# A change to a kernel

A Trainium2 kernel in raw Bass. Each change is traced through the code before it is run; then its result is given, and at the end why.

## The inputs

From the reference program:

~~~python
kernel_name = 'mk_perceiver_d1_seqx_r8_b7f3fa'
~~~

The reference program's inputs, by name, type and shape:

~~~text
x: float32 [16, 64, 128]
ctx_1024: float32 [16, 1601, 128]
L0_xattn_Wq: float32 [128, 128]
L0_xattn_bq: float32 [128]
L0_xattn_Wk: float32 [128, 128]
L0_xattn_bk: float32 [128]
L0_xattn_Wv: float32 [128, 128]
L0_xattn_bv: float32 [128]
L0_xattn_Wo: float32 [128, 128]
L0_xattn_bo: float32 [128]
L0_attn_ln1_w: float32 [128]
L0_attn_ln1_b: float32 [128]
L0_attn_ln2_w: float32 [128]
L0_attn_ln2_b: float32 [128]
L0_attn_in_proj_w: float32 [644, 128]
L0_attn_conv_w: float32 [384, 4]
L0_attn_conv_b: float32 [384]
L0_attn_dt_bias: float32 [4]
L0_attn_A_log: float32 [4]
L0_attn_D_param: float32 [4]
L0_attn_norm_w: float32 [256]
L0_attn_out_proj_w: float32 [128, 256]
L0_attn_fc_w: float32 [512, 128]
L0_attn_fc_b: float32 [512]
L0_attn_proj_w: float32 [128, 512]
L0_attn_proj_b: float32 [128]
L0_ffn_centroid: float32 [8, 128]
L0_ffn_Wg: float32 [8, 128, 342]
L0_ffn_bg: float32 [8, 342]
L0_ffn_W1: float32 [8, 128, 342]
L0_ffn_b1: float32 [8, 342]
L0_ffn_W2: float32 [8, 342, 128]
L0_ffn_b2: float32 [8, 128]
~~~

## The kernel

This version passes the check below. Parts that the changes do not touch are left out, as marked.

~~~python
from contextlib import ExitStack
import concourse.bass as bass
from concourse import mybir
ALU = mybir.AluOpType
ACT = mybir.ActivationFunctionType
AX = mybir.AxisListType
F32 = mybir.dt.float32
BF16 = mybir.dt.bfloat16
P = 128
B, LQ, LK = 16, 64, 1601
H, HD = 16, 8
T = B * LQ
NT = T // P
EPS = 1e-5
G = 4
GH = H // G
PAIR = 2 * HD
TERM = 3 * PAIR
HALVES = (0, 64)
NK = (LK + P - 1) // P
CH = 401
LKP = NK * P
LKS = 1632
VW, VH = GH * HD + 2, GH - 1
# ... lines 25 to 31 stand in the diff
K2_UNITS = (7, 10)
V_BK, V_BQ, V_LN1W, V_LN1B, V_LN2W, V_LN2B = 0, 1, 5, 6, 7, 8
V_CW, V_CB, V_D, V_NW, V_FCB = 9, 21, 24, 26, 28
V_BQL = 32
NV = 36
R_BV, R_BO, R_PB, R_ALOG, R_DTB = 0, 128, 256, 384, 388
NR = 392
MH = 4
E, NH, HT = 8, 3, 114
# ... lines 41 to 55 left out
def tail_at(i, k):
    at = NK * (i - B + 2) + k - TAIL
    found = [("w", p, 0) for p in range(3) if at == 5 * p + 5]
    found += [("s", p, 0) for p in range(3) if at == 5 * p]
    return found + [("o", p, 0) for p in range(3) if at == 5 * p + 4]
TOKENS = (0, P, 512, T)
# ... lines 62 to 88 left out
EMPTIED = {what: emptied(what) for what in ring_order()}
HOLDERS = ring_order()
def attention(nc, A, keep):
    with ExitStack() as ctx:
        def sb(name, shape, dt=F32):
            return ctx.enter_context(nc.sbuf_tensor(name, shape, dt))
# ... lines 95 to 173 left out
        s_laid = sem("s_laid")
# ... lines 175 to 181 left out
        def is_empty(e, what):
            act_did, count = EMPTIED[what]
            e.wait_ge(s_by_act if act_did else s_by_dve, count)
# ... lines 185 to 195 left out
        def _(sp):
# ... lines 197 to 201 left out
            def load_later():
# ... lines 203 to 205 left out
                sp.dma_start(keep.rows[:], A["rows"].to_broadcast([P, NR])).then_inc(s_later, 16)
# ... lines 207 to 212 left out
            def load(i, b):
# ... lines 214 to 217 left out
                for r in range(4):
                    at_step(i, C_STEP + r)
                    rows = slice(32 * r, 32 * r + 32)
                    sp.dma_start(ctx_in[rows, b % 2, :], A["ctx"][rows, b, :]).then_inc(s_ctx[b % 2], 16)
            def stack(i, b):
# ... lines 223 to 229 left out
                for t in range(2):
                    if t:
                        at_step(i, H_STEP)
                    for half in HALVES:
                        at = half + PAIR * t
                        sp.dma_start(k_stack[at:at + PAIR, n, :, :], k_hi[half:half + 64, :]).then_inc(done, 16)
# ... lines 236 to 240 left out
                for half in HALVES:
                    at = half + PAIR * 2
                    sp.dma_start(k_stack[at:at + PAIR, n, :, :], k_lo[half:half + 64, :]).then_inc(done, 16)
# ... lines 244 to 257 left out
            for i in range(-2, B):
# ... lines 259 to 266 left out
                if i == B - 4:
                    load_experts(0)
                    load_experts(1)
                    sp.dma_start(sel_in, A["sel"].rearrange("k h c -> k (h c)")).then_inc(s_selin, 16)
# ... lines 271 to 277 left out
        def _(pool):
# ... lines 279 to 281 left out
            pool.tensor_tensor(wkv_hi[:], wkv[:], one[:].unsqueeze(2).to_broadcast([P, 2, P]),
                               ALU.mult).then_inc(s_wsplit, 1)
            pool.wait_ge(s_wsplit, 1)
            pool.tensor_tensor(wkv_lo[:], wkv[:], wkv_hi[:], ALU.subtract).then_inc(s_wsplit, 1)
            def split(b):
# ... lines 287 to 290 left out
                pool.tensor_tensor(ctx_hi[:, n, 0:LK], ctx_in[:, n, :], one[:].to_broadcast([P, LK]),
                                   ALU.mult).then_inc(s_splithi, 1)
# ... lines 293 to 295 left out
            def split_keys(b):
                is_empty(pool, ("k", b, 1))
                pool.wait_ge(*stacks_of(b - 1))
                pool.tensor_tensor(k_hi[:, 0:LK], k_full[:, 0:LK], one[:].to_broadcast([P, LK]),
                                   ALU.mult).then_inc(s_khi, 1)
                pool.wait_ge(s_khi, b)
                pool.tensor_tensor(k_lo[:, 0:LK], k_full[:, 0:LK], k_hi[:, 0:LK], ALU.subtract).then_inc(s_klo, 1)
            def lay_queries(b):
# ... lines 304 to 307 left out
                for r in range(2):
                    pool.tensor_scalar(q_cur[:, b % NQ, :, r, :], q_terms[:, :, LQ * b:LQ * b + LQ],
                                       keep.marks[:, r:r + 1], None, ALU.mult).then_inc(s_qcur, 1)
# ... lines 311 to 325 left out
            def split_experts(m):
                pool.wait_ge(s_stage[m % 2], 16 * (m // 2 + 1))
                got = ctx_in[:, m % 2, 0:4 * NH * HT]
                hi = keep.w_hi[:, 2 * m:2 * m + 2].rearrange("p e g c -> p (e g c)")
                lo = keep.w_lo[:, 2 * m:2 * m + 2].rearrange("p e g c -> p (e g c)")
                pool.tensor_tensor(hi, got, one[:].to_broadcast([P, 4 * NH * HT]), ALU.mult).then_inc(s_expert, 1)
                pool.wait_ge(s_expert, 2 * m + 1)
                pool.tensor_tensor(lo, got, hi, ALU.subtract).then_inc(s_expert, 1)
            split_experts(0)
            split_experts(1)
            pool.wait_ge(s_later, 7 * 16)
# ... lines 337 to 343 stand in the diff
            pool.wait_ge(s_selin, 16)
            pool.tensor_copy(keep.sel[:].rearrange("k h c -> k (h c)"), sel_in).then_inc(s_laid, 1)
            pool.tensor_copy(keep.ident_bf[:], keep.ident[:]).then_inc(s_laid, 1)
            split_experts(2)
            split_experts(3)
        @block.tensor
        def _(pe):
            def product3(out, lhs_hi, lhs_lo, rhs_hi, rhs_lo):
# ... lines 352 to 354 left out
            def turn_x(part):
                w, first = half_free(pe, ("x", part, 0)), TOKENS[part]
                for t in range(first // P, TOKENS[part + 1] // P):
                    pe.wait_ge(s_xn, t + 1)
                    last = pe.transpose(wide[:, w, t * P - first:t * P - first + P], xn[:, t, :], keep.ident[:])
                last.then_inc(s_wide, 1)
            def queries(part, pair):
                w, toks = half_free(pe, ("q", part, pair)), slice(TOKENS[part], TOKENS[part + 1])
                is_empty(pe, ("x", part, 0))
                for j in range(2 if part else G):
                    at = 512 * j if part else P * j
                    last = pe.matmul(wide[:, w, at:at + toks.stop - toks.start], wq[:, 2 * pair + j, :],
                                     xnT[:, toks], start=True, stop=True)
                last.then_inc(s_wide, 1)
            def keys(b, half):
# ... lines 370 to 374 left out
                for c in range(2):
                    at = CH * (2 * half + c)
                    last = product3(wide[:, w, 512 * c:512 * c + CH], wkv_hi[:, 0, :], wkv_lo[:, 0, :],
                                    ctx_hi[:, n, at:at + CH], ctx_lo[:, n, at:at + CH])
                last.then_inc(s_wide, 1)
            def vals(b, half):
                n, w = b % 2, half_free(pe, ("v", b, half))
                for k in range(7 * half, 7 + 6 * half):
                    at = P * (k - 7 * half)
                    ks = slice(k * P, k * P + P)
                    last = product3(wide[:, w, at:at + P], ctx_hi[:, n, ks], ctx_lo[:, n, ks],
                                    wkv_hi[:, 1, :], wkv_lo[:, 1, :])
                last.then_inc(s_wide, 1)
            def maxima(b, u):
# ... lines 389 to 393 left out
                at = min(CH * part, LK - CH)
# ... lines 395 to 403 left out
            def turn_sums(p):
                w = half_free(pe, ("s", p, 0))
                pe.wait_ge(s_sums, 4 * p + 4)
                for t in range(2):
                    for j in range(GH):
                        at = P * (GH * t + j)
# ... lines 410 to 509 left out
        def _(act):
# ... lines 511 to 513 left out
            for half, there in enumerate((s_head, s_ctx[0])):
                ks = slice(2 * CH * half, min(2 * CH * half + 2 * CH, LK))
                act.wait_ge(there, 16)
                nc.scalar.copy(ctx_hi[:, 0, ks], ctx_in[:, 0, ks]).then_inc(s_first, 1)
            def first_keys(half):
                w = filled(act, ("k", 0, half))
                nc.scalar.activation(k_hi[:, 2 * CH * half:2 * CH * half + 2 * CH].rearrange("p (c k) -> p c k", c=2),
                                     wide[:, w, :].rearrange("p (c k) -> p c k", c=2)[:, :, 0:CH], ACT.Identity,
                                     bias=keep.vecs[:, V_BK:V_BK + 1]).then_inc(s_khi0, 1)
            def normalise(t):
                nc.scalar.activation(xn[:, t, :], keep.x[:, t, :], ACT.Identity, bias=shift_x[:, t:t + 1],
                                     scale=rstd[:, t:t + 1]).then_inc(s_xn, 1)
            def turned(part):
                w, toks = filled(act, ("x", part, 0)), slice(TOKENS[part], TOKENS[part + 1])
                nc.scalar.copy(xnT[:, toks], wide[:, w, 0:toks.stop - toks.start]).then_inc(s_by_act, 1)
            def query_high(part, pair):
# ... lines 530 to 533 left out
                for j in range(2 if part else G):
                    g, at = 2 * pair + j, 512 * j if part else P * j
                    last = nc.scalar.activation(q_high[:, n % 2, at:at + m], wide[:, w, at:at + m], ACT.Identity,
                                                bias=keep.vecs[:, V_BQL + g:V_BQL + g + 1],
                                                scale=keep.marks[:, M_LOW:M_LOW + 1])
# ... lines 539 to 543 left out
            nc.scalar.activation(rstd[:], rstd[:], ACT.Sqrt).then_inc(s_sqrt, 1)
# ... lines 545 to 556 left out
            def keys_out(b, half):
# ... lines 558 to 561 left out
                nc.scalar.activation(k_full[:, 2 * CH * half:2 * CH * half + 2 * CH].rearrange(
                    "p (c k) -> p c k", c=2), src, ACT.Identity,
                    bias=keep.vecs[:, V_BK:V_BK + 1]).then_inc(s_by_act, 1)
# ... lines 565 to 571 left out
            def sums_out(b):
                act.wait_ge(s_pv, NK * (b + 1))
                nc.scalar.copy(keep.sums[:, :, b * LQ:b * LQ + LQ],
                               sums[:, 0:GH * LQ].rearrange("p (j q) -> p j q", j=GH)).then_inc(s_sums, 1)
# ... lines 576 to 586 left out
            for i in range(B):
                for k in range(NK):
                    m, step = keys_of(k), NK * i + k
                    for p in range(2):
# ... lines 591 to 593 left out
                        nc.scalar.activation(
                            probs[0:m, step % NPROB, :].rearrange("r (g p c) -> r p g c", g=G, p=2)[:, p],
                            score[0:m, (2 * step + p) % NSCORE, :].rearrange("r (g c) -> r g c", g=G), ACT.Exp,
                            scale=HD ** -0.5).then_inc(s_exp, 1)
# ... lines 598 to 603 left out
        def _(dve):
            dve.memset(values[:].rearrange("p n k (g c) -> p (n k g) c", c=VW)[:, :, 0:VW:VW - 1],
                       1.0).then_inc(s_init, 1)
            for buf in (ctx_hi, ctx_lo):
                dve.memset(buf[:, :, LK:LKP], 0.0).then_inc(s_init, 1)
            for buf in (k_hi, k_lo):
                dve.memset(buf[:, LK:LKS], 0.0).then_inc(s_init, 1)
# ... lines 611 to 624 left out
            dve.tensor_scalar(rstd[:], mean_var[:, :, 1], EPS, None, ALU.add).then_inc(s_stat, 1)
# ... lines 626 to 628 left out
            dve.scalar_tensor_tensor(out=shift_x[:], in0=mean_var[:, :, 0], scalar=-1.0, in1=rstd[:],
                                     op0=ALU.mult, op1=ALU.mult).then_inc(s_norm, 1)
            dve.wait_ge(s_const, 16 * 5)
            dve.wait_ge(s_init, 6)
            for half in range(2):
# ... lines 634 to 636 left out
                dve.scalar_tensor_tensor(
# ... lines 638 to 640 left out
                    op0=ALU.add, op1=ALU.subtract).then_inc(s_klo0, 1)
                dve.wait_ge(s_klo0, half + 1)
                dve.sem_inc(s_by_dve, 1)
            for n, (_, part, pair) in enumerate(Q_ORDER):
                w, toks = filled(dve, ("q", part, pair)), slice(TOKENS[part], TOKENS[part + 1])
                dve.wait_ge(s_qhigh, n + 1)
                for j in range(2 if part else G):
                    g, at, m = 2 * pair + j, 512 * j if part else P * j, toks.stop - toks.start
# ... lines 649 to 673 left out
            def shifts(b):
# ... lines 675 to 679 left out
                dve.scalar_tensor_tensor(out=shift[:, :], in0=shift_hi[:, :],
                                         scalar=keep.marks[0:16, M_SIGN:M_SIGN + 1], in1=wide[0:16, w, 0:P],
                                         op0=ALU.mult, op1=ALU.add).then_inc(s_shift, 1)
# ... lines 683 to 685 left out
            def count(ins):
                small[0] += 1
                ins.then_inc(s_small, 1)
            def settle():
                dve.wait_ge(s_small, small[0])
            def divide(p):
# ... lines 692 to 702 left out
                for j in range(GH):
                    at = 1 + HD * j - 2 * (j // VH)
# ... lines 705 to 708 left out
                dve.tensor_tensor(o_tok[:, both, :], o_tok[:, both, :],
                                  keep.rows[:, R_BV:R_BV + P].unsqueeze(1).to_broadcast([P, 2, P]),
                                  ALU.add).then_inc(s_otok, 1)
# ... lines 712 to 770 left out
def mamba_mlp(nc, A, keep):
    with ExitStack() as ctx:
        def sb(name, shape, dt=F32):
            return ctx.enter_context(nc.sbuf_tensor(name, shape, dt))
# ... lines 775 to 778 left out
        rows, vecs, ident = keep.rows, keep.vecs, keep.ident
# ... lines 780 to 789 left out
        xbc = sb("xbc", [P, 4, T])
        zg = sb("zg", [P, 2, T])
        dt_x = sb("dt_x", [P, NT, MH])
        dt_a = sb("dt_a", [P, NT, MH])
        dt_e = sb("dt_e", [P, NT, MH])
        dt_u = sb("dt_u", [P, NT, MH])
        dt_l = sb("dt_l", [P, NT, MH])
        dt_m = sb("dt_m", [P, NT, MH])
        dt = sb("dt", [P, NT, MH])
        decay = sb("decay", [P, NT, MH])
        a_exp = sb("a_exp", [P, MH])
        sel, ident_bf, delta, wout_n = keep.sel, keep.ident_bf, keep.delta, keep.wout
# ... lines 802 to 810 stand in the diff
        ones = sb("ones", [P, 1])
        dtx = keep.sums[:, 0:2, :].rearrange("p c (t k) -> p (c t) k", k=2 * P)
        y_sq = keep.sums[:, 2:4, :]
        hid = conv
# ... lines 815 to 821 stand in the diff
        def tok(t):
            return slice(t * P, t * P + P)
        def half(h):
            return slice(512 * h, 512 * h + 512)
        def bank(n):
            return ps[:, n // 2, half(n % 2)] if n < 6 else pt[:, n - 6, :]
        MM_BANK = ((2, 3, 4), (5, 0, 1))
        Z_BANK = ((4, 7), (6, 5))
# ... lines 830 to 835 stand in the diff
            sp.dma_start(keep.bgu[:], A["bgu"]).then_inc(s["w"], 16)
            sp.dma_start(keep.b2[:], A["b2"]).then_inc(s["w"], 16)
            sp.dma_start(keep.cent[:], A["cent"]).then_inc(s["w"], 16)
            sp.wait_ge(s["w"], 64)
        @block.gpsimd
        def _(pool):
            for t in range(NT):
# ... lines 843 to 859 stand in the diff
                for k in range(2):
                    for j in range(GH):
                        last = pe.transpose(bank(2 + k)[:, tok(j)], keep.sums[:, j, tok(6 + k)], ident[:])
                last.then_inc(s["turn"], 1)
            def turn_tokens():
                pe.wait_ge(s["o"], 1)
                for k in range(2):
                    last = pe.transpose(bank(6)[:, tok(k)], o_tok[:, k, :], ident[:])
                last.then_inc(s["ot"], 1)
            def project_tokens():
                pe.wait_ge(s["otc"], 1)
                for k in range(2):
                    last = pe.matmul(bank(7)[:, tok(k)], oT[:, k, :], keep.wo[:], start=True, stop=True)
                last.then_inc(s["att"], 1)
            def turn_v(n, h, b):
                for t in range(4 * h, 4 * h + 4):
                    pe.wait_ge(s["ln"], n * NT + t + 1)
                    last = pe.transpose(bank(b)[:, tok(t % 4)], v[:, t, :], ident[:])
                last.then_inc(s["vt"], 1)
            def project_x(h, c):
                pe.matmul(bank(MM_BANK[h][c]), keep.win[:, 256 + P * c:256 + P * c + P], vT[:, half(h)],
# ... lines 881 to 891 left out
            for t in range(NT):
                last = pe.matmul(bank(6)[:, MH * t:MH * t + MH], vT[:, tok(t)], keep.win[:, 640:644],
# ... lines 894 to 897 left out
            for h in range(2):
                for c in range(2):
                    if c == 0:
                        pe.wait_ge(*((s["conv"], 3), (s["dts"], 2))[h])
                    elif h:
                        pe.wait_ge(s["conv"], 4)
                    pe.matmul(bank(Z_BANK[h][c]), keep.win[:, P * c:P * c + P], vT[:, half(h)],
                              start=True, stop=True).then_inc(s["zin"], 1)
            def spread(c):
                if c == 1:
                    pe.wait_ge(s["conv"], 6)
                if c >= 2:
# ... lines 910 to 917 stand in the diff
                    pe.wait_ge(s["dtx"], t - 1)
                for c in range(2):
                    last = pe.transpose(pt[:, t % 2, P * c:P * c + P], xbc[:, c, tok(t)], ident[:])
                last.then_inc(s["xt"], 1)
            pe.wait_ge(s["dp"], 3)
            for t in range(NT):
                last = pe.matmul(ps[0:3 * MH, 1, tok(t)], decay_parts[:, t, :], ident_bf[:], start=True, stop=True)
            last.then_inc(s["dpt"], 1)
            pe.wait_ge(s["dpc"], 1)
            spread(0)
# ... lines 928 to 935 stand in the diff
            spread(1)
            pe.wait_ge(s["zsil"], 4)
            turn_x(0)
            turn_x(1)
            spread(2)
            overlap(1)
# ... lines 942 to 958 stand in the diff
                pe.wait_ge(s["yc"], 2 * h + 2)
                for t in range(4 * h, 4 * h + 4):
# ... lines 961 to 969 stand in the diff
                pe.wait_ge(s["vtc"], 3 + h)
                for c in range(4):
                    if h == 0 and c == 3:
                        turn_v(1, 1, 1)
                    pe.matmul(bank(FC_BANK[h][c]), keep.wfc[:, P * c:P * c + P], vT[:, half(h)],
                              start=True, stop=True).then_inc(s["fc"], 1)
            for h in range(2):
                pe.wait_ge(s["gelu"], 4 * h + 4)
                for t in range(4):
                    for c in range(4):
                        last = pe.matmul(bank(FC_BANK[h][t])[:, 0:P], hid[:, c, tok(4 * h + t)], keep.wproj[:, c, :],
# ... lines 981 to 983 left out
            pe.wait_ge(s["cen"], 2)
            pe.wait_ge(s["vtc"], 5)
            pe.matmul(bank(2)[:, 0:E], keep.ones[:], keep.cent_sq[:], start=True, stop=True)
            for t in range(4):
                last = pe.matmul(bank(2)[:, E * t + E:E * t + 2 * E], keep.tT[:, tok(t)], keep.cent[:],
                                 start=True, stop=True)
            last.then_inc(s["dots"], 1)
            turn_v(2, 1, TURN_BANK[1])
        @block.scalar
        def _(act):
            def root(n, buf):
                if n > 1:
                    act.wait_ge(s["var"], n - 1)
                nc.scalar.activation(buf, buf, ACT.Sqrt).then_inc(s["sq"], 1)
            def turned(n, h, w, b):
                act.wait_ge(s["vt"], 2 * n + h + 1)
                nc.scalar.activation(vT[:, half(h)], bank(h), ACT.Identity, bias=vecs[:, b:b + 1],
                                     scale=vecs[:, w:w + 1]).then_inc(s["vtc"], 1)
            def last_tap(h, c):
                act.wait_ge(s["mm"], 3 * h + c + 1)
                nc.scalar.activation(conv[:, c, half(h)], bank(MM_BANK[h][c]), ACT.Identity,
                                     bias=vecs[:, V_CB + c:V_CB + c + 1],
                                     scale=vecs[:, V_CW + 4 * c + 3:V_CW + 4 * c + 4]).then_inc(s["tap"], 1)
            root(1, rstd12[:, :, 0:4])
            turned(0, 0, V_LN1W, V_LN1B)
            act.wait_ge(s["ot"], 1)
            nc.scalar.copy(oT[:].rearrange("p t c -> p (t c)"), bank(6)[:, 0:2 * P]).then_inc(s["otc"], 1)
# ... lines 1011 to 1013 left out
            turned(0, 1, V_LN1W, V_LN1B)
            def conv_silu(h):
                for c in range(4):
                    act.wait_ge(s["conv"], 3 * h + min(c, 2) + 1)
                    m, src = (P, conv[:, c, half(h)]) if c < 2 else (64, conv[64 * (c - 2):64 * (c - 1), 2, half(h)])
                    nc.scalar.activation(xbc[0:m, c, half(h)], src, ACT.Silu).then_inc(s["silu"], 1)
            def gate_silu(h):
                for c in range(2):
                    act.wait_ge(s["zin"], 2 * h + c + 1)
                    nc.scalar.activation(zg[:, c, half(h)], bank(Z_BANK[h][c]), ACT.Silu).then_inc(s["zsil"], 1)
            act.wait_ge(s["dts"], 4)
            nc.scalar.activation(dt_e[:], dt_a[:], ACT.Exp).then_inc(s["dte"], 1)
            nc.scalar.activation(a_exp[:], rows[:, R_ALOG:R_ALOG + MH], ACT.Exp).then_inc(s["dte"], 1)
            last_tap(0, 2)
            last_tap(1, 0)
            act.wait_ge(s["dts"], 5)
            nc.scalar.activation(dt_l[:], dt_u[:], ACT.Ln).then_inc(s["dte"], 1)
# ... lines 1031 to 1041 stand in the diff
                    conv_silu(1)
# ... lines 1043 to 1049 stand in the diff
                    nc.scalar.square(y_sq[:, c, half(h)], y[:, c, half(h)]).then_inc(s["ysq"], 1)
            for h in range(2):
                act.wait_ge(s["r"], 2 * h + 2)
                nc.scalar.activation(rms[:, 4 * h:4 * h + 4], rms[:, 4 * h:4 * h + 4], ACT.Sqrt).then_inc(s["rq"], 1)
# ... lines 1054 to 1062 stand in the diff
            for h in range(2):
                root(5 + h, rstd[:, 4 * h:4 * h + 4])
                if h == 0:
                    act.wait_ge(s["vt"], 5)
                    nc.scalar.copy(keep.tT[:, half(0)], bank(TURN_BANK[0])).then_inc(s["vtc"], 1)
            act.wait_ge(s["vt"], 6)
            nc.scalar.copy(keep.tT[:, half(1)], bank(TURN_BANK[1])).then_inc(s["vtc"], 1)
        @block.vector
        def _(dve):
            st = [0]
            def count(ins):
                st[0] += 1
                ins.then_inc(s["st"], 1)
            def settle():
                dve.wait_ge(s["st"], st[0])
            def one_by_one(*steps):
                for ins in steps:
                    count(ins())
                    settle()
            def moments(src, h, ahead=None):
                for t in range(4 * h, 4 * h + 4):
                    if ahead:
                        ahead(t)
                    count(dve.bn_stats(stats[:, t, :], src[:, t, :]))
                settle()
                for t in range(4 * h, 4 * h + 4):
                    count(dve.bn_aggr(mean_var[:, t, :], stats[:, t, :]))
                settle()
            def norm_request(src, h, ahead=None):
                moments(src, h, ahead)
                r = rstd[:, 4 * h:4 * h + 4]
                one_by_one(lambda: dve.tensor_scalar(r, mean_var[:, 4 * h:4 * h + 4, 1], EPS, None, ALU.add))
                dve.reciprocal(r, r).then_inc(s["var"], 1)
            def norm_apply(src, h, n, scales):
                dve.wait_ge(s["sq"], n)
                for t in range(4 * h, 4 * h + 4):
                    dve.tensor_scalar(v[:, t, :], src[:, t, :], mean_var[:, t, 0:1], scales[:, t:t + 1],
                                      ALU.subtract, ALU.mult).then_inc(s["ln"], 1)
            dve.memset(ones[:], 1.0).then_inc(s["ones"], 1)
            def divide_last():
# ... lines 1103 to 1105 left out
                raw = ps[:, 1, :].rearrange("p (t j g c) -> p t g j c", t=2, j=GH, g=G)
                count(dve.reciprocal(r[:, :, :, 0:VH], raw[:, :, :, 0:VH, 0]))
                count(dve.reciprocal(r[:, :, :, VH], raw[:, :, :, VH, 31]))
                settle()
                for j in range(GH):
                    at = 1 + HD * j - 2 * (j // VH)
                    count(dve.tensor_tensor(o[:, :, :, j, :], raw[:, :, :, j, at:at + HD],
                                            r[:, :, :, j].unsqueeze(3).to_broadcast([P, 2, G, HD]), ALU.mult))
                settle()
                dve.tensor_tensor(o_tok[:], o_tok[:],
                                  rows[:, R_BV:R_BV + P].unsqueeze(1).to_broadcast([P, 2, P]),
                                  ALU.add).then_inc(s["o"], 1)
            def residual_last():
                dve.wait_ge(s["att"], 1)
                dve.tensor_tensor(x1[:, 6:8, :], x1[:, 6:8, :],
                                  bank(7)[:, 0:2 * P].rearrange("p (t c) -> p t c", t=2), ALU.add).then_inc(s["x1"], 1)
            def second_moments():
# ... lines 1123 to 1135 left out
                dve.tensor_tensor(both, w, a, ALU.mult).then_inc(s["var"], 1)
# ... lines 1137 to 1141 left out
            def convolve(h, c):
                dve.wait_ge(s["tap"], 3 * h + c + 1)
# ... lines 1144 to 1146 left out
                for k in range(1, 4):
                    settle()
                    ins = dve.scalar_tensor_tensor(out=dst[:, :, k:], in0=src[:, :, 0:LQ - k],
                                                   scalar=cw[:, 3 - k:4 - k], in1=dst[:, :, k:],
                                                   op0=ALU.mult, op1=ALU.add)
                    if k < 3:
                        count(ins)
# ... lines 1154 to 1156 left out
            def step(ins):
                n[0] += 1
                ins.then_inc(s["dts"], 1)
                dve.wait_ge(s["dts"], n[0])
            def per_head(ap):
                return ap.unsqueeze(1).to_broadcast([P, NT, MH])
# ... lines 1163 to 1165 left out
            step(dve.tensor_tensor(dt_x[:], bank(6)[:, 0:MH * NT].rearrange("p (t h) -> p t h", h=MH),
                                   per_head(rows[:, R_DTB:R_DTB + MH]), ALU.add))
            step(dve.tensor_scalar(dt_a[:], dt_x[:], -1.0, None, ALU.mult))
# ... lines 1169 to 1172 left out
            step(dve.tensor_scalar(dt_u[:], dt_e[:], 1.0, None, ALU.add))
            step(dve.tensor_scalar(dt_a[:], dt_u[:], -1.0, None, ALU.add))
            step(dve.tensor_scalar(dt_m[:], dt_a[:], 0.0, None, ALU.is_equal))
            step(dve.tensor_tensor(dt_a[:], dt_a[:], dt_m[:], ALU.add))
            step(dve.reciprocal(dt_a[:], dt_a[:]))
            step(dve.tensor_tensor(dt_a[:], dt_a[:], dt_e[:], ALU.mult))
            convolve(1, 0)
            dve.wait_ge(s["dte"], 3)
            step(dve.tensor_tensor(dt_m[:], dt_m[:], dt_l[:], ALU.add))
            step(dve.tensor_tensor(dt_m[:], dt_m[:], dt_a[:], ALU.mult))
            step(dve.tensor_tensor(dt[:], dt[:], dt_m[:], ALU.add))
            step(dve.tensor_tensor(decay[:], dt[:], per_head(a_exp[:, 0:MH]), ALU.mult))
            assert n[0] == DT_LAST - 1
            convolve(1, 1)
            dve.wait_ge(s["dts"], DT_LAST)
            rest = decay
            for part in range(3):
                to = decay_parts[:, :, MH * part:MH * part + MH]
                if part < 2:
                    count(dve.tensor_copy(to, rest[:]))
                    settle()
                    dve.tensor_tensor(decay_rest[:], rest[:], to, ALU.subtract).then_inc(s["dp"], 1)
                    dve.wait_ge(s["dp"], part + 1)
                    rest = decay_rest
                else:
# ... lines 1198 to 1204 stand in the diff
                if c % 2 == 0:
                    dve.wait_ge(s["cb"], c // 2 + 1)
                if c == 0:
# ... lines 1208 to 1216 stand in the diff
                                      pt[:, t % 2, 0:2 * P].rearrange("p (h c) -> p h c", h=MH),
                                      dt[:, t, :].unsqueeze(2).to_broadcast([P, MH, 64]),
                                      ALU.mult).then_inc(s["dtx"], 1)
            dve.wait_ge(s["zsil"], 4)
# ... lines 1221 to 1232 stand in the diff
                dve.wait_ge(s["out"], h + 1)
                dve.tensor_scalar(rms[:, tiles], bank(6 + h)[:, tiles], 1.0 / 256, EPS,
                                  ALU.mult, ALU.add).then_inc(s["r"], 1)
                dve.wait_ge(s["r"], 2 * h + 1)
                dve.reciprocal(rms[:, tiles], rms[:, tiles]).then_inc(s["r"], 1)
                if h:
                    norm_apply(y1, 0, 3, rstd)
                dve.wait_ge(s["rq"], h + 1)
                for t in range(4 * h, 4 * h + 4):
                    dve.scalar_tensor_tensor(out=y1[:, t, :], in0=ps[:, CB_SLOT, tok(t)], scalar=rms[:, t:t + 1],
                                             in1=u[:, t, :], op0=ALU.mult, op1=ALU.add).then_inc(s["y1"], 1)
                dve.wait_ge(s["y1"], 4 * h + 4)
                norm_request(y1, h)
            norm_apply(y1, 1, 4, rstd)
            one_by_one(lambda: dve.tensor_tensor(keep.x[:], x1[:], y1[:], ALU.add),
                       lambda: dve.tensor_tensor(keep.x[:], keep.x[:], rows[:, R_PB:R_PB + P].unsqueeze(
                           1).to_broadcast([P, NT, P]), ALU.add))
            for h in range(2):
                def add(t):
                    dve.wait_ge(s["pr"], t + 1)
                    one_by_one(lambda: dve.tensor_tensor(keep.x[:, t, :], keep.x[:, t, :],
                                                         bank(FC_BANK[h][t % 4])[:, 0:P], ALU.add))
                norm_request(keep.x, h, add)
                norm_apply(keep.x, h, 5 + h, rstd)
            dve.wait_ge(s["dots"], 1)
            count(dve.tensor_copy(keep.dots[:], bank(2)[:, 0:5 * E]))
            one_by_one(lambda: dve.tensor_tensor(keep.norms[:], rstd[:], rstd[:], ALU.mult),
                       lambda: dve.scalar_tensor_tensor(out=keep.norms[:], in0=mean_var[:, :, 1], scalar=float(P),
                                                        in1=keep.norms[:], op0=ALU.mult, op1=ALU.mult))
            dve.wait_ge(s["vtc"], 5)
            dve.tensor_copy(keep.t_hi[:, half(0)], keep.tT[:, half(0)]).then_inc(s["tsp"], 1)
            dve.wait_ge(s["tsp"], 1)
            dve.tensor_tensor(keep.t_lo[:, half(0)], keep.tT[:, half(0)], keep.t_hi[:, half(0)],
                              ALU.subtract).then_inc(s["tsp"], 1)
def experts(nc, A, keep, out):
    with ExitStack() as ctx:
        def sb(name, shape, dt=F32):
            return ctx.enter_context(nc.sbuf_tensor(name, shape, dt))
# ... lines 1271 to 1274 left out
        tT, ident = keep.tT, keep.ident
# ... lines 1276 to 1298 left out
        def tok(t):
            return slice(t * P, t * P + P)
# ... lines 1301 to 1330 left out
        def _(pe):
            def route(step):
# ... lines 1333 to 1337 left out
                if step == 3:
                    pe.wait_ge(s["sel"], 1)
# ... lines 1340 to 1377 left out
        def _(act):
            def route(step):
                if step == 0:
                    act.wait_ge(s["top"], NT + 1)
                    nc.scalar.activation(far[:], far[:], ACT.Sqrt).then_inc(s["te"], 1)
                if step == 1:
                    act.wait_ge(s["rt"], 5)
                    nc.scalar.activation(gap[:], gap[:], ACT.Tanh, scale=0.5).then_inc(s["te"], 1)
# ... lines 1386 to 1390 left out
            def gates(e, h, par, between):
# ... lines 1392 to 1395 left out
                for n in range(NH):
# ... lines 1397 to 1399 left out
                    nc.scalar.activation(gate[:, w, :], gu[0:HT, w, 0, :], ACT.Silu,
                                         bias=gate_bias[:, par, n:n + 1]).then_inc(s["gate"], 1)
            per_expert(act, gates, lambda e, h, part: None, route)
        @block.vector
        def _(dve):
# ... lines 1405 to 1417 left out
            def route(part):
                if part == 0:
                    for h in range(2):
                        if h:
                            dve.wait_ge(s["nrm"], 1)
                        dots = small[:, 0, 0:4 * E] if h else keep.dots[:, E:5 * E]
# ... lines 1424 to 1438 left out
                if part == 4:
                    dve.wait_ge(s["b2"], 1)
                    dve.wait_ge(s["acc"], 2 * E)
                    dve.tensor_tensor(acc[:], acc[:], small[:].rearrange("p h (t c) -> p (h t) c", c=P),
                                      ALU.add).then_inc(s["sel"], 1)
                    dve.wait_ge(s["sel"], 2)
# ... lines 1445 to 1449 left out
                step(dve.tensor_scalar(wts[:, :, 0], gap[:], -0.5, 0.5, ALU.mult, ALU.add))
                step(dve.tensor_scalar(wts[:, :, 1], gap[:], 0.5, 0.5, ALU.mult, ALU.add))
                for k, to in ((0, pick), (1, we)):
                    step(dve.tensor_tensor(to[:], per_expert_of(keep.iota[:].unsqueeze(1)),
                                           per_expert_of(top_f[:, :, k:k + 1]), ALU.is_equal))
                    step(dve.tensor_tensor(to[:], to[:], per_expert_of(wts[:, :, k:k + 1]), ALU.mult))
                dve.tensor_tensor(we[:], we[:], pick[:], ALU.add).then_inc(s["sel"], 1)
                dve.wait_ge(s["sel"], 1)
            def weigh(e, h, part):
# ... lines 1459 to 1461 left out
                for t in range(4):
                    k = 4 * h + t
                    last = dve.scalar_tensor_tensor(
                        out=acc[:, k, :], in0=down[:, h, P * t:P * t + P],
                        scalar=we[:, k, bass.ds(e, 1)], in1=acc[:, k, :], op0=ALU.mult, op1=ALU.add)
                last.then_inc(s["acc"], 1)
            def hidden(e, h, par, between):
                for n in range(NH):
                    w = (3 * h + n) % 2
                    dve.wait_ge(s["gate"], e * 6 + (3 * h + n + 1))
                    dve.scalar_tensor_tensor(
                        out=hid[:, h, n, :], in0=gu[0:HT, w, 1, :],
                        scalar=bgu[:, bass.ds(e, 1), 1, n:n + 1].rearrange("p e c -> p (e c)"),
                        in1=gate[:, w, :], op0=ALU.add, op1=ALU.mult).then_inc(s["hid"], 1)
                if between:
                    between(1)
            per_expert(dve, hidden, weigh, route)
class Keep:
    pass
def program(nc, A, out):
    with ExitStack() as ctx:
        def sb(name, shape, dt=F32):
            return ctx.enter_context(nc.sbuf_tensor("keep_" + name, shape, dt))
# ... lines 1485 to 1491 stand in the diff
        keep.sums = sb("sums", [P, GH, T])
        keep.wo = sb("wo", [P, P])
        keep.win = sb("win", [P, 644])
        keep.wout = sb("wout", [P, 2, P])
        keep.wfc = sb("wfc", [P, 4 * P])
# ... lines 1497 to 1503 stand in the diff
        keep.mean_var = sb("mean_var", [P, NT, 2])
        keep.rstd12 = sb("rstd12", [P, 2, NT])
        keep.var12 = sb("var12", [P, NT])
        attention(nc, A, keep)
        keep.tT = sb("tT", [P, T])
        keep.bgu = sb("bgu", [HT, E, 2, NH])
        keep.b2 = sb("b2", [E, P])
        keep.cent = sb("cent", [P, E])
        keep.cent_sq = sb("cent_sq", [P, E])
        keep.ones = sb("ones", [P, P])
        keep.norms = sb("norms", [P, NT])
        keep.dots = sb("dots", [P, 5 * E])
        keep.t_hi = sb("t_hi", [P, T], BF16)
        keep.t_lo = sb("t_lo", [P, T], BF16)
        keep.w2 = sb("w2", [HT, E, NH, P])
        mamba_mlp(nc, A, keep)
        experts(nc, A, keep, out)
def lay_out(a):
    import numpy as np
    f = np.float32
    g = {k.replace("L0_", ""): np.asarray(v) for k, v in a.items()}
    wq = np.zeros((P, G, 2, 4, 2, HD), f)
# ... lines 1526 to 1536 stand in the diff
    def cols(v):
        return v.reshape(-1, P).T
    conv = g["attn_conv_w"].reshape(3, P, 4).transpose(1, 0, 2).reshape(P, 12)
    vecs = np.concatenate([
        cols(bk.reshape(-1)), bq.reshape(P, G), cols(g["attn_ln1_w"]), cols(g["attn_ln1_b"]),
        cols(g["attn_ln2_w"]), cols(g["attn_ln2_b"]), conv, cols(g["attn_conv_b"]),
        cols(np.repeat(g["attn_D_param"], 64)), cols(g["attn_norm_w"]), cols(g["attn_fc_b"]),
        np.where(marks[:, M_LOW:M_LOW + 1] > 0, bq.reshape(P, G), 0).astype(f)], 1)
    rows = np.concatenate([g["xattn_bv"], g["xattn_bo"], g["attn_proj_b"], g["attn_A_log"],
                           g["attn_dt_bias"]])[None]
    c = np.ascontiguousarray
    return {
        "x": c(g["x"].reshape(T, P)),
        "ctx": c(g["ctx_1024"].transpose(2, 0, 1)),
        "ident": np.eye(P, dtype=f),
        "nident": -np.eye(P, dtype=f),
        "marks": marks,
        "vecs": c(vecs),
        "iota": np.tile(np.arange(E, dtype=f), (P, 1)),
        "sel": c(np.broadcast_to(np.tile(np.eye(MH, dtype=f), (3, 1))[:, :, None], (3 * MH, MH, P))),
        "rows": c(rows),
        "wkv": c(np.stack([wk.reshape(P, P), g["xattn_Wv"].T], 1)),
        "wq": wq.reshape(P, G, P),
        "wo": c(g["xattn_Wo"].T),
        "win": c(g["attn_in_proj_w"].T),
        "wout": c(g["attn_out_proj_w"].T.reshape(2, P, P).transpose(1, 0, 2)),
        "wfc": c(g["attn_fc_w"].T),
        "wproj": c(g["attn_proj_w"].T.reshape(4, P, P).transpose(1, 0, 2)),
        "cent": c(g["ffn_centroid"].T),
        "wgu": c(np.stack([g["ffn_Wg"], g["ffn_W1"]], 0).transpose(2, 1, 0, 3)),
        "bgu": c(np.stack([g["ffn_bg"], g["ffn_b1"]], 0).reshape(2, E, NH, HT).transpose(3, 1, 0, 2)),
        "w2": c(g["ffn_W2"].reshape(E, NH, HT, P).transpose(2, 0, 1, 3)),
        "b2": c(g["ffn_b2"]),
    }
def kernel(**inputs):
    import numpy as np
# ... lines 1573 to 1581 left out
    return np.asarray(r.results[0]["out_0"]).reshape(B, LQ, P)
~~~

## The check

Each version is built for the chip and then run in the instruction-level simulator with its race detector on. The run must end, and the outputs must be finite and agree with the reference within bounds. A version can fail by a data race, a semaphore race, a deadlock, NaN or inf, wrong values, a read of memory that it has not written, or a refusal by the build. The simulator fills memory that was never written with NaN and refuses most reads of bytes that still belong to an earlier tile.

## Change 1, to the kernel above

~~~diff
--- before.py
+++ after.py
@@ -25,7 +25,7 @@
 NPROB, NSCORE, NSLOT, NQ = 4, 3, 3, 4
 PREFETCH = 3
 LEAD = 5
-M_LOW, M_SIGN = 2, 3
+M_LOW, M_SIGN, M_FIRST = 2, 3, 4
 V_STEPS, K_STEPS = (2, 5), (6, 8)
 H_STEP, L_STEP, C_STEP = 1, 3, 5
 TAIL = 10
@@ -337,7 +337,11 @@
             pool.wait_ge(s_xn, NT)
             pool.tensor_tensor(keep.x[:], keep.x[:], keep.rows[:, R_BO:R_BO + P].unsqueeze(1).to_broadcast(
                 [P, NT, P]), ALU.add).then_inc(s_xbias, 1)
-            pool.tensor_copy(keep.delta[:], keep.ident[:].unsqueeze(1).to_broadcast([P, 8, P])).then_inc(s_laid, 1)
+            pool.tensor_tensor(keep.delta[:], keep.ident[:, 0:LQ].unsqueeze(1).to_broadcast([P, 8, LQ]),
+                               keep.ident[:, LQ:P].unsqueeze(1).to_broadcast([P, 8, LQ]), ALU.add).then_inc(s_laid, 1)
+            for c in range(2):
+                pool.tensor_scalar(keep.skip[:, c, :], keep.ident[:], keep.vecs[:, V_D + c:V_D + c + 1], None,
+                                   ALU.mult).then_inc(s_laid, 1)
             for c in range(2):
                 pool.tensor_scalar(keep.wout[:, c, :], keep.wout[:, c, :], keep.vecs[:, V_NW + c:V_NW + c + 1], None,
                                    ALU.mult).then_inc(s_laid, 1)
@@ -802,9 +806,10 @@
         decay_parts = sb("decay_parts", [P, NT, 3 * MH], BF16)
         decay_rest = sb("decay_rest", [P, NT, MH])
         decayT = sb("decayT", [3 * MH, T], BF16)
-        decay_all = sb("decay_all", [P, 2, 8 * P])
-        gain = sb("gain", [P, 2, 8 * P])
-        mix = sb("mix", [P, NT, MH, P])
+        decay_all = sb("decay_all", [P, 2, 8 * LQ])
+        gain = sb("gain", [P, 2, 8 * LQ])
+        mix = sb("mix", [P, NT, MH, LQ])
+        root_of = sb("root_of", [P, 1])
         y = sb("y", [P, 2, T])
         rms = sb("rms", [P, NT])
         y1 = sb("y1", [P, NT, P])
@@ -815,7 +820,7 @@
         ps = pb("ps", [P, 3, 1024])
         pt = pb("pt", [P, 2, 512])
         names = ("w turn o ot otc att x1 st var sq u ln vt vtc dtp dts dte mm conv silu zin zsil "
-                 "ones dp dpt dpc tsp cen dots tap bc bcc bc0 scan cb mix xt dtx ya yc ysq yss out r rq y1 "
+                 "ones dp dpt dpc tsp cen dots tap bc bcc scan cb mix xt dtx ya yc ysq out r rq y1 "
                  "fc gelu pr")
         s = {n: sem("t_" + n) for n in names.split()}
         block = ctx.enter_context(nc.Block())
@@ -830,6 +835,10 @@
         FC_BANK = ((2, 3, 4, 6), (7, 0, 1, 5))
         TURN_BANK = (4, 6)
         BC_SLOT, CB_SLOT, YA_SLOT = (1, 0, 1, 0), 2, (0, 1)
+        def cb_out(t):
+            return ps[:, CB_SLOT, 512 * (t // 4) + LQ * (t % 4):512 * (t // 4) + LQ * (t % 4) + LQ]
+        def y_out(h, b, c):
+            return ps[:, YA_SLOT[h], 512 * b + 256 * c:512 * b + 256 * c + 256].rearrange("p (t q) -> p t q", q=LQ)
         @block.sync
         def _(sp):
             sp.dma_start(keep.w2[:], A["w2"]).then_inc(s["w"], 16)
@@ -843,17 +852,9 @@
                 pool.wait_ge(s["sq"], t // 4 + 1)
                 pool.tensor_scalar(u[:, t, :], x1[:, t, :], mean_var[:, t, 0:1], rstd12[:, 0, t:t + 1],
                                    ALU.subtract, ALU.mult).then_inc(s["u"], 1)
-            for c in range(4):
-                pool.wait_ge(s["bcc"], c + 1)
-                pool.memset(decay_all[:, c % 2, :].rearrange("p (c q) -> p c q", q=LQ)[:, :, 0:1],
-                            0.0).then_inc(s["bc0"], 1)
             pool.memset(keep.ones[:], 1.0).then_inc(s["cen"], 1)
             pool.wait_ge(s["w"], 64)
             pool.tensor_tensor(keep.cent_sq[:], keep.cent[:], keep.cent[:], ALU.mult).then_inc(s["cen"], 1)
-            for h in range(2):
-                pool.wait_ge(s["ysq"], 2 * h + 2)
-                pool.tensor_tensor(y_sq[:, 0, half(h)], y_sq[:, 0, half(h)], y_sq[:, 1, half(h)],
-                                   ALU.add).then_inc(s["yss"], 1)
         @block.tensor
         def _(pe):
             def turn_last():
@@ -910,8 +911,11 @@
                     pe.wait_ge(s["bcc"], c - 1)
                 for t in range(2):
                     for h in range(MH):
-                        last = pe.matmul(ps[:, BC_SLOT[c], P * (MH * t + h):P * (MH * t + h) + P],
-                                         sel[:, h, :], decayT[:, tok(2 * c + t)], start=True, stop=True)
+                        at = LQ * (MH * t + h)
+                        for b in range(2):
+                            first = P * (2 * c + t) + LQ * b
+                            last = pe.matmul(ps[LQ * b:LQ * b + LQ, BC_SLOT[c], at:at + LQ],
+                                             sel[:, h, 0:LQ], decayT[:, first:first + LQ], start=True, stop=True)
                 last.then_inc(s["bc"], 1)
             def turn_x(t):
                 if t >= 2:
@@ -928,8 +932,11 @@
             def overlap(h):
                 pe.wait_ge(s["silu"], 4 * h + 4)
                 for t in range(4 * h, 4 * h + 4):
-                    last = pe.matmul(ps[:, CB_SLOT, tok(t)], xbc[0:64, 2, tok(t)], xbc[0:64, 3, tok(t)],
-                                     start=True, stop=True)
+                    for b in range(2):
+                        first = P * t + LQ * b
+                        last = pe.matmul(cb_out(t)[LQ * b:LQ * b + LQ, :],
+                                         xbc[0:64, 2, first:first + LQ], xbc[0:64, 3, first:first + LQ],
+                                         start=True, stop=True)
                 last.then_inc(s["cb"], 1)
             pe.wait_ge(s["zsil"], 1)
             overlap(0)
@@ -942,17 +949,29 @@
             spread(3)
             for t in range(2, NT):
                 turn_x(t)
+            def skipped(h2):
+                pe.wait_ge(s["bcc"], 4)
+                pe.wait_ge(s["silu"], 4 * h2 + 2)
+                for b in range(2):
+                    for c in range(2):
+                        pe.matmul(y_out(h2, b, c), keep.skip[:, c, :],
+                                  xbc[:, c, half(h2)].rearrange("p (t b q) -> p t b q", b=2, q=LQ)[:, :, b, :],
+                                  start=(c == 0), stop=False, skip_group_check=True)
+            skipped(0)
             for h2 in range(2):
-                pe.wait_ge(s["bcc"], 4)
-                pe.wait_ge(s["dtx"], 4 * h2 + 4)
                 for t in range(4):
                     pe.wait_ge(s["mix"], 4 * h2 + t + 1)
+                    pe.wait_ge(s["dtx"], 4 * h2 + t + 1)
                     for h in range(MH):
                         r = 64 * (h % 2)
-                        last = pe.matmul(ps[r:r + 64, YA_SLOT[h2], 512 * (h // 2) + P * t:512 * (h // 2) + P * t + P],
-                                         dtx[:, 4 * h2 + t, 64 * h:64 * h + 64], mix[:, 4 * h2 + t, h, :],
-                                         start=True, stop=True)
+                        for b in range(2):
+                            rows = slice(LQ * b, LQ * b + LQ)
+                            last = pe.matmul(y_out(h2, b, h // 2)[r:r + 64, t, :],
+                                             dtx[rows, 4 * h2 + t, 64 * h:64 * h + 64], mix[rows, 4 * h2 + t, h, :],
+                                             start=False, stop=True, skip_group_check=True)
                 last.then_inc(s["ya"], 1)
+                if h2 == 0:
+                    skipped(1)
             pe.wait_ge(s["mix"], NT)
             pe.wait_ge(s["ones"], 1)
             for h in range(2):
@@ -961,9 +980,11 @@
                     for c in range(2):
                         last = pe.matmul(ps[:, CB_SLOT, tok(t)], y[:, c, tok(t)], wout_n[:, c, :],
                                          start=(c == 0), stop=(c == 1))
-                pe.wait_ge(s["yss"], h + 1)
+                pe.wait_ge(s["ysq"], 2 * h + 2)
                 for t in range(4 * h, 4 * h + 4):
-                    last = pe.matmul(bank(6 + h)[:, t:t + 1], y_sq[:, 0, tok(t)], ones[:], start=True, stop=True)
+                    for c in range(2):
+                        last = pe.matmul(bank(6 + h)[:, t:t + 1], y_sq[:, c, tok(t)], ones[:],
+                                         start=(c == 0), stop=(c == 1))
                 last.then_inc(s["out"], 1)
             turn_v(1, 0, 0)
             for h in range(2):
@@ -1031,11 +1052,13 @@
             last_tap(1, 1)
             last_tap(1, 2)
             act.wait_ge(s["dts"], DT_LAST - 1)
-            nc.scalar.activation(decay[:], decay[:], ACT.Exp, scale=-1.0).then_inc(s["dts"], 1)
+            nc.scalar.activation(decay[:], decay[:], ACT.Exp, bias=keep.marks[:, M_FIRST:M_FIRST + 1],
+                                 scale=-1.0).then_inc(s["dts"], 1)
             conv_silu(0)
             act.wait_ge(s["dpt"], 1)
             nc.scalar.copy(decayT[:], ps[0:3 * MH, 1, :]).then_inc(s["dpc"], 1)
             gate_silu(0)
+            act.wait_ge(s["ones"], 1)
             for c in range(4):
                 if c == 1:
                     gate_silu(1)
@@ -1043,7 +1066,9 @@
                 act.wait_ge(s["bc"], c + 1)
                 if c >= 2:
                     act.wait_ge(s["scan"], c - 1)
-                nc.scalar.copy(decay_all[:, c % 2, :], ps[:, BC_SLOT[c], :]).then_inc(s["bcc"], 1)
+                nc.scalar.copy(decay_all[:, c % 2, :], ps[:, BC_SLOT[c], 0:8 * LQ]).then_inc(s["bcc"], 1)
+                if c == 1:
+                    nc.scalar.activation(root_of[:], ones[:], ACT.Sqrt)
             for h in range(2):
                 for c in range(2):
                     act.wait_ge(s["yc"], 2 * h + c + 1)
@@ -1054,9 +1079,10 @@
                 if h:
                     turned(1, 0, V_LN2W, V_LN2B)
                 root(3 + h, rstd[:, 4 * h:4 * h + 4])
-            turned(1, 1, V_LN2W, V_LN2B)
             for h in range(2):
                 for c in range(4):
+                    if h == 0 and c == 3:
+                        turned(1, 1, V_LN2W, V_LN2B)
                     act.wait_ge(s["fc"], 4 * h + c + 1)
                     nc.scalar.activation(hid[:, c, half(h)], bank(FC_BANK[h][c]), ACT.Gelu,
                                          bias=vecs[:, V_FCB + c:V_FCB + c + 1]).then_inc(s["gelu"], 1)
@@ -1198,7 +1224,7 @@
                     dve.tensor_copy(to, rest[:]).then_inc(s["dp"], 1)
             convolve(1, 2)
             for c in range(4):
-                dve.wait_ge(s["bc0"], c + 1)
+                dve.wait_ge(s["bcc"], c + 1)
                 dve.tensor_tensor_scan(gain[:, c % 2, :], decay_all[:, c % 2, :],
                                        delta[:].rearrange("p c q -> p (c q)"), 0.0,
                                        ALU.mult, ALU.add).then_inc(s["scan"], 1)
@@ -1208,9 +1234,9 @@
                     dve.wait_ge(s["dts"], DT_LAST)
                 dve.wait_ge(s["scan"], c + 1)
                 for t in (2 * c, 2 * c + 1):
-                    dve.tensor_tensor(mix[:, t, :, :], gain[:, c % 2, half(t % 2)].rearrange(
-                        "p (h q) -> p h q", h=MH), ps[:, CB_SLOT, tok(t)].unsqueeze(1).to_broadcast([P, MH, P]),
-                        ALU.mult).then_inc(s["mix"], 1)
+                    dve.tensor_tensor(mix[:, t, :, :], gain[:, c % 2, 256 * (t % 2):256 * (t % 2) + 256].rearrange(
+                        "p (h q) -> p h q", h=MH), cb_out(t).unsqueeze(1).to_broadcast(
+                        [P, MH, LQ]), ALU.mult).then_inc(s["mix"], 1)
                 for t in (2 * c, 2 * c + 1):
                     dve.wait_ge(s["xt"], t + 1)
                     dve.tensor_tensor(dtx[:, t, :].rearrange("p (h c) -> p h c", h=MH),
@@ -1221,12 +1247,10 @@
             for h in range(2):
                 dve.wait_ge(s["ya"], h + 1)
                 for c in range(2):
-                    count(dve.scalar_tensor_tensor(out=y[:, c, half(h)], in0=xbc[:, c, half(h)],
-                                                   scalar=vecs[:, V_D + c:V_D + c + 1],
-                                                   in1=ps[:, YA_SLOT[h], half(c)], op0=ALU.mult, op1=ALU.add))
-                    settle()
-                    dve.tensor_tensor(y[:, c, half(h)], y[:, c, half(h)], zg[:, c, half(h)],
-                                      ALU.mult).then_inc(s["yc"], 1)
+                    def by_batch(buf):
+                        return buf[:, c, half(h)].rearrange("p (t b q) -> p b t q", b=2, q=LQ)
+                    got = ps[:, YA_SLOT[h], :].rearrange("p (b c t q) -> p c b t q", b=2, c=2, q=LQ)[:, c]
+                    dve.tensor_tensor(by_batch(y), got, by_batch(zg), ALU.mult).then_inc(s["yc"], 1)
             dve.wait_ge(s["u"], NT)
             for h in range(2):
                 tiles = slice(4 * h, 4 * h + 4)
@@ -1485,7 +1509,7 @@
         keep = Keep()
         keep.x = sb("x", [P, NT, P])
         keep.ident = sb("ident", [P, P])
-        keep.marks = sb("marks", [P, 4])
+        keep.marks = sb("marks", [P, 5])
         keep.vecs = sb("vecs", [P, NV])
         keep.rows = sb("rows", [P, NR])
         keep.iota = sb("iota", [P, E])
@@ -1497,7 +1521,8 @@
         keep.wproj = sb("wproj", [P, 4, P])
         keep.w_hi = sb("w_hi", [P, E, 2, NH * HT], BF16)
         keep.w_lo = sb("w_lo", [P, E, 2, NH * HT], BF16)
-        keep.delta = sb("delta", [P, 8, P])
+        keep.delta = sb("delta", [P, 8, LQ])
+        keep.skip = sb("skip", [P, 2, P])
         keep.sel = sb("sel", [3 * MH, MH, P], BF16)
         keep.ident_bf = sb("ident_bf", [P, P], BF16)
         keep.stats = sb("stats", [P, NT, 6])
@@ -1526,11 +1551,12 @@
     bq = np.zeros((2, 4, 2, HD, G), f)
     wq[:, :, :, :3] = g["xattn_Wq"].T.reshape(P, G, 2, 1, 2, HD)
     bq[:, :3] = g["xattn_bq"].reshape(G, 2, 1, 2, HD).transpose(1, 2, 3, 4, 0)
-    marks = np.zeros((2, 4, 2, HD, 4), f)
+    marks = np.zeros((2, 4, 2, HD, 5), f)
     for h in range(2):
         marks[:, :3, h, :, h] = 1
     marks[:, 1, :, :, M_LOW] = 1
-    marks = marks.reshape(P, 4)
+    marks = marks.reshape(P, 5)
+    marks[0, M_FIRST] = marks[LQ, M_FIRST] = -1e4
     marks[4:8, M_SIGN] = marks[12:16, M_SIGN] = -1
     wk = g["xattn_Wk"].T.reshape(P, G, 2, 2, HD).transpose(0, 2, 3, 4, 1)
     bk = g["xattn_bk"].reshape(G, 2, 2, HD).transpose(1, 2, 3, 0)
~~~

### Trace

Step 1. Hunks in order.
- M_FIRST = 4 is a new column of `keep.marks`.
- Pool setup: `keep.delta` becomes a folded identity [P,8,64]. `keep.skip` [P,2,P] = ident × D is new. `s_laid` gets two more increments.
- `decay_all`, `gain` and `mix` are halved, and `root_of` [P,1] is new.
- Semaphores `bc0` and `yss` are dropped.
- Helpers `cb_out` and `y_out` are added.
- Pool loses the memset of column 0 and the add of the `y_sq` halves.
- `spread` writes 64×64 blocks into one bank, and `overlap` writes 64×64 blocks.
- `skipped` and the y matmuls now accumulate. The sum of squares accumulates over c.
- ACT: `decay` gets a bias, there is a wait on `ones`, the copy is shorter, a dummy Sqrt is added, and `turned(1, 1)` moves.
- DVE: the scan waits on `bcc`, `mix` has new slices, and y becomes one multiply from PSUM.
- `marks` becomes five wide, and `delta`/`skip` are declared in `program`.

Step 2. Marks. `marks[0, M_FIRST] = marks[LQ, M_FIRST] = -1e4`. A tile holds 128 tokens, two batches of 64, so partitions 0 and 64 are the first tokens. ACT computes exp(-decay - 1e4) = 0 there: finite, no NaN. Other columns keep indices 0 to 3. The three bf16 parts of 0 are 0, so `decayT` is zero at each batch's first token, which replaces the memset. The bias is a [P,1] pointer, legal for ACTIVATE. The load of `marks` is on an omitted line; the buffer was already read by column.

Step 3. Pool setup operands. Is `keep.vecs` there when `skip` is made? The unchanged `keep.wout` multiply, which reads `keep.vecs`, follows with no wait between, so any wait for it comes earlier. `ident` was read by the old delta line too. All operands are SBUF, so Pool may touch them. `skip` is read only in the next block, as `delta` is. No printed line waits on `s_laid`, so two extra counts disturb nothing visible.

Step 4. Spread, c=0. t=0, h=0, b=0: `ps[0:64, 1, 0:64]` from `decayT[:, 0:64]`; b=1 goes to partitions 64:128 from 64:128. Last: t=1, h=3, at=64·7=448, ending at 512, one bank. K=12 always starts at partition 0, so there is one row tile; only the column tile differs. Each matmul is a single start/stop, so cleared bits do no harm to stored data. c=3 reads tokens 768..1023, the last ones. Reuse: c=2 into slot 1 waits `bcc` 1, c=3 into slot 0 waits `bcc` 2, c=1 waits `conv` 6.

Step 5. Copy and scan. ACT copies 512 columns into `decay_all[:, c % 2, :]`; for c=2 it waits `scan` 1, the end of scan 0. DVE waits `bcc` c+1, so ACT's write is complete. The data is 0 at column 0 of each 64-group, so the state resets; delta[p,q] is 1 where p mod 64 = q. Thus gain[s,q] is the product of decays after s, and zero for q below s. Layout 256·t + 64·h matches the slice `256 * (t % 2)` with h=4, q=64.

Step 6. Overlap. t=0: bank 4 columns 0:64; t=3: 192:256; t=4: bank 5 columns 0:64. Both b use SBUF rows 0:64 and different column tiles. `overlap(1)` writes bank 5 while DVE may read bank 4: different banks. Bank 4 was freed by `zsil` 1 and bank 5 by `zsil` 4. mix then has one PSUM input, legal for VectorE.

Step 7. Accumulating y. Does `start=(c == 0)` destroy anything? For b=0, c=0 the matmul clears the bits of the whole of bank 0 in all four quadrants and writes columns 0:256. c=1 without start finds clear bits in 256:512 and overwrites. Then the heads, with start=False, find bits set and add. This matches the Trainium skill's PSUM page: `first_mm` clears the bank's bits on the written quadrants, and a later matmul without it overwrites where clear and adds where set. Between `skipped(0)` and the heads nothing else starts in banks 0 or 1; `skipped(1)` starts in banks 2 and 3 after the first `ya`. Arithmetic: diag(D)ᵀ·x = D·x, in partition channel order, as the old scalar multiply did.

Step 8. Heads. b=0 reads partitions 0:64 and writes bank 0; b=1 reads 64:128 and writes bank 1. Could two row tiles meet in one bank, which the PSUM page calls an error? `512 * b` puts each row tile in its own bank. Last trip h2=1, t=3, h=3, b=1: partitions 64:128, slot 1, columns 512+256+192 to 1024, in range. The operands are ordered by `mix` 4·h2+t+1 and `dtx` 4·h2+t+1, ending at 8 and 8.

Step 9. Are banks free at `skipped`? `bcc` 4 covers slots 0 and 1 of the spreads. Bank 1 last held the conv product, whose tap had to be read before `conv` 6, waited in `spread(1)`. Bank 3 last held the decay transposes, copied under `dpc`. `silu` 2 and 6 cover xbc chunks 0 and 1 of each half.

Step 10. Deadlock. `skipped(0)` needs `bcc` 4, which needs `bc` 4 (spread(3), issued earlier) and `scan` 2. DVE's scans need `bcc`, and mixing needs `cb` 2 from `overlap(1)`, also earlier on PE. `turn_x(7)` waits `dtx` 6, which needs `xt` 6, earlier. ACT's wait on `ones` is met by a DVE memset near the block's start. No cycle.

Step 11. y on DVE. `got` is [P,2,4,64] with b step 512, t step 64; `by_batch` has b step 64, t step 128. Both order (b,t,q). Three free dims are already used in `divide_last` with steps 512, 32, 1. The read spans two banks after `ya`, when PE is not in that slot. `zg` was waited on with `zsil` 4.

Step 12. Sum of squares. `ysq` 2h+2 covers both c; each column opens with start at c=0 and adds at c=1 before the next column clears bits. Bank 6+h is free because PE has passed `dtx` 8. Removing Pool's add leaves no printed `yss` wait. Pool now reaches `cent_sq` sooner, still after `w` 64.

Step 13. Moved `turned(1, 1)`. PE issues fc(0,0..2), `turn_v(1, 1, 1)`, then fc(0,3), with no gelu wait. ACT runs gelu 0..2, then waits `vt` 4, then fc 4. The order agrees. `vtc` still goes 3 then 4, and bank 1 is rewritten by fc(1,2) only after `vtc` 4.

Step 14. Small points. `root_of` is written once and read by none; `ones` is ready. `rows` becomes local in PE's function, but printed PE lines never use it as `keep.rows`. Space: delta saves 2048 bytes, skip adds 1024, the mamba buffers shrink.

Step 15. Weighing. No fault found. The riskiest access is the open accumulation across `skipped` and the heads. It is closed by `start=(c == 0)` being the only start in each bank until DVE reads it, with `512 * b` parting the row tiles. The remaining doubt lies in omitted lines. The forecast is a pass.

Verdict before the run: it passes the check (chance of passing: 87 in 100).

### Result

The version passed the check. It also gave the right result on a Trainium2 chip.

## Why change 1 passed

A near version failed with a data race:

~~~text
PsumBankConflict: PSUM bank conflict (core 0): PE WRITE(ps) and the earlier DVE READ(ps) both use PSUM bank 4, partitions 0-31, and nothing orders them: the earlier instruction is DVE instruction #501 and engine PE is only synchronized with DVE instructions through #498.
Prior Instruction I-9101 : DVE TensorTensor out=[dt.float32@mix_set+256:[[2048, 128], [1, 256]]] in=[dt.float32@gain_set+256:[[1024, 128], [1, 256]], dt.float32@ps_set+2112:[[3072, 128], [0, 4], [1, 64]]] op=AluOpType.mult  update:S[t_mix]++1
[cut]
~~~

From that version to this one:

~~~diff
--- before.py
+++ after.py
@@ -836,4 +836,6 @@
         TURN_BANK = (4, 6)
         BC_SLOT, CB_SLOT, YA_SLOT = (1, 0, 1, 0), 2, (0, 1)
+        def cb_out(t):
+            return ps[:, CB_SLOT, 512 * (t // 4) + LQ * (t % 4):512 * (t // 4) + LQ * (t % 4) + LQ]
         def y_out(h, b, c):
             return ps[:, YA_SLOT[h], 512 * b + 256 * c:512 * b + 256 * c + 256].rearrange("p (t q) -> p t q", q=LQ)
@@ -933,5 +935,5 @@
                     for b in range(2):
                         first = P * t + LQ * b
-                        last = pe.matmul(ps[LQ * b:LQ * b + LQ, CB_SLOT, LQ * t:LQ * t + LQ],
+                        last = pe.matmul(cb_out(t)[LQ * b:LQ * b + LQ, :],
                                          xbc[0:64, 2, first:first + LQ], xbc[0:64, 3, first:first + LQ],
                                          start=True, stop=True)
@@ -955,5 +957,5 @@
                         pe.matmul(y_out(h2, b, c), keep.skip[:, c, :],
                                   xbc[:, c, half(h2)].rearrange("p (t b q) -> p t b q", b=2, q=LQ)[:, :, b, :],
-                                  start=True, stop=False, skip_group_check=True)
+                                  start=(c == 0), stop=False, skip_group_check=True)
             skipped(0)
             for h2 in range(2):
@@ -1234,5 +1236,5 @@
                 for t in (2 * c, 2 * c + 1):
                     dve.tensor_tensor(mix[:, t, :, :], gain[:, c % 2, 256 * (t % 2):256 * (t % 2) + 256].rearrange(
-                        "p (h q) -> p h q", h=MH), ps[:, CB_SLOT, LQ * t:LQ * t + LQ].unsqueeze(1).to_broadcast(
+                        "p (h q) -> p h q", h=MH), cb_out(t).unsqueeze(1).to_broadcast(
                         [P, MH, LQ]), ALU.mult).then_inc(s["mix"], 1)
                 for t in (2 * c, 2 * c + 1):
~~~

The easiest break is `overlap(1)`. PE issues it right after `spread(2)`, and none of its printed waits is on `mix`. DVE may then still be reading the first half's blocks for `mix`.

`cb_out(t)` keeps this right. Its term `512 * (t // 4)` puts t=0..3 in bank 4 at columns 0:256 and t=4..7 in bank 5. PE therefore writes bank 5 while DVE reads bank 4. Bank 5's earlier gate product is gone by `pe.wait_ge(s["zsil"], 4)`.

The near version put every block at `LQ * t`. All eight t fill columns 0:512 of slot 2, which is bank 4 alone. The message names a DVE read at `ps_set+2112`. Since 2112 = 2048 + 64, that is t=1, and its output `mix_set+256` agrees. The message does not print the PE write. It is likely `overlap(1)`, at columns 256:512 of the same bank: the later product into this slot follows `pe.wait_ge(s["mix"], NT)`.

The columns are disjoint, yet the pair conflicts. The PSUM page supplies that rule: two engines at once on one bank and quadrant collide even at disjoint columns, and on the chip this is an error. No chip run of the near version is shown.

The trace in hindsight. The forecast was right. Step 6 decided it: "`overlap(1)` writes bank 5 while DVE may read bank 4: different banks" is the protection whose lack the near version's message shows. Recounted, t=3 ends at column 256 of bank 4 and t=4 begins at 512. Step 15 ranked the accumulation in y as the riskiest access and only step 6 covered the place shown to break; the reasoning on y in steps 7 and 8 stands. The near version also had `start=True` for both c in `skipped`. By the rule in step 7, the start at c=1 would clear the bits that c=0 had set, so the heads would overwrite D·x there. That is a separate fault, in banks 0 to 3, and the message about bank 4 does not report it.



Step 2 left the load of `marks`, and step 3 left waits on `s_laid`, to omitted lines. The pass settles both for the simulator, and the right result on the chip agrees.

To carry over. When PSUM blocks are packed more tightly, recount which bank each lands in, and check that no engine writes a bank another may still be reading, even at other columns.
